# A change to a kernel

A Trainium2 kernel in raw Bass. Each change is traced through the code before it is run; then its result is given, and at the end why.

## The inputs

From the reference program:

~~~python
kernel_name = 'mk_prb_d1_jaxref_r4_e2b38f'
~~~

The reference program's inputs, by name, type and shape:

~~~text
L0_attn_hidden_states: float32 [2, 4096, 512]
L0_attn_Wq: float32 [512, 512]
L0_attn_Wk: float32 [512, 512]
L0_attn_Wv: float32 [512, 512]
L0_attn_Wb: float32 [512, 16]
L0_attn_o_norm_weight: float32 [32]
L0_attn_Wo: float32 [512, 512]
L0_ffn_gate_w: float32 [512, 1536]
L0_ffn_up_w: float32 [512, 1536]
L0_ffn_down_w: float32 [1536, 512]
L0_ffn_gate_scale: float32 [1536]
L0_ffn_up_scale: float32 [1536]
L0_ffn_down_scale: float32 [512]
~~~

## The kernel

This version passes the check below. Parts that the changes do not touch are left out, as marked.

~~~python
import concourse.bass as bass
from concourse import mybir
from contextlib import ExitStack
BATCH, LENGTH, DM = 2, 4096, 512
HEADS, DH = 16, 32
INNER = 1536
P = 128
SPAN_B = 256
SPANS = LENGTH // SPAN_B
TOK = BATCH * SPAN_B
TILES = TOK // P
CHUNK = 32
STEPS = SPAN_B // CHUNK
BC = BATCH * STEPS
QUADS = P // DH
MS = HEADS // QUADS
KT_ = DM // P
IC = INNER // P
# ... lines 19 to 27 left out
FUSE_RING = 4
SPLIT = 11
LOW_FIRST = 4
LOW_AT = {18: 1, 30: 2}
LEAD = 15
OUT_AT = {17: 0, 19: 1, 21: 2, 24: 3}
# ... lines 34 to 39 stand in the diff
    return job if job < JOB_DN + 3 else DENSE - 1
def delta_block_kernel(nc: bass.Bass, x: bass.AP, wq: bass.AP, wk: bass.AP, wv: bass.AP, wb: bass.AP,
                       onw: bass.AP, wo: bass.AP, gate_w: bass.AP, up_w: bass.AP, down_w: bass.AP,
                       gate_s: bass.AP, up_s: bass.AP, down_s: bass.AP, out: bass.AP):
    F32, F16, BF16, I32 = mybir.dt.float32, mybir.dt.float16, mybir.dt.bfloat16, mybir.dt.int32
    ALU = mybir.AluOpType
    ACT = mybir.ActivationFunctionType
    AX = mybir.AxisListType.X
# ... lines 48 to 50 left out
    with ctx:
        def sb(name, shape, dt=F32):
            return ctx.enter_context(nc.sbuf_tensor(name, shape, dt))
        def sem(name):
            return ctx.enter_context(nc.semaphore(name))
        w_hi = sb("w_hi", [P, KT_, 3 * DM + P], F16)
        w_lo = sb("w_lo", [P, KT_, 3 * DM + P], F16)
        wo_hi = sb("wo_hi", [P, MS, DM], F16)
        wo_lo = sb("wo_lo", [P, MS, DM], F16)
        wgu = sb("wgu", [P, KT_, 2 * INNER], F16)
        wd = sb("wd", [P, IC, DM], BF16)
        xs = sb("xs", [P, 2, TILES, DM])
        xt_hi = sb("xt_hi", [P, KT_, TOK], F16)
        xt_lo = sb("xt_lo", [P, KT_, TOK], F16)
        f_hi = sb("f_hi", [P, IC, TOK], F16)
        f_lo = sb("f_lo", [P, IC, TOK], F16)
        sg = sb("sg", [P, 2, TOK])
        fuse = sb("fuse", [P, FUSE_RING, TOK])
# ... lines 69 to 71 left out
        at = sb("at", [P, 2048])
        mt = sb("mt", [P, 2048])
# ... lines 74 to 82 left out
        stats = sb("stats", [P, TILES, 6])
        mv = sb("mv", [P, TILES, 2])
        var_e = sb("var_e", [P, TILES])
# ... lines 86 to 92 stand in the diff
        us = sb("us", [P, IC])
        usf = sb("usf", [P, IC])
        row_inv = sb("row_inv", [P, IC])
        row_fs = sb("row_fs", [P, IC])
        bound = sb("bound", [P, 2 * IC])
        b_a = sb("b_a", [P, IC])
        b_b = sb("b_b", [P, IC])
        ds_row = sb("ds_row", [P, DM])
        onw4 = sb("onw4", [P, 1])
        wb_raw = sb("wb_raw", [P, KT_, HEADS])
# ... lines 103 to 107 left out
        D = [ctx.enter_context(nc.psum_tensor(f"D{b}", [P, 512], F32)) for b in range(4)]
        T = [ctx.enter_context(nc.psum_tensor(f"T{b}", [P, 512], F32)) for b in range(4)]
        kt, pt, vt = (kpv[:, i, :].rearrange("p (n d) -> p n d", d=DH) for i in range(3))
        t_flat = qt[:, :, :].rearrange("p n d -> p (n d)")
        a_nat = at[:, :].rearrange("p (g n s) -> p g n s", g=2, n=32)
        t_prob = t_flat.rearrange("p (g i c) -> p g i c", g=2, i=CHUNK)
        m_prob = mt[:, :].rearrange("p (g j i) -> p g j i", g=2, j=CHUNK)
        tt = mt[:, :].rearrange("p (n t) -> p n t", t=CHUNK)
        xn = at[:, :].rearrange("p (j d) -> p j d", j=TILES)
        o_hi, o_lo = f_hi[:, IC - MS:, :], f_lo[:, IC - MS:, :]
        kq_flat = kq[:, :, :, :].rearrange("p n a t -> p (n a t)")
        o_t = kq_flat[:, 0:2048].rearrange("p (m n) -> p m n", m=MS)
# ... lines 120 to 139 stand in the diff
        var_ready, rstd_ready, xn_ready = sem("var_ready"), sem("rstd_ready"), sem("xn_ready")
        xt_hi_ready, xt_lo_ready = sem("xt_hi_ready"), sem("xt_lo_ready")
        k_raw, q_raw, v_raw, b_raw = sem("k_raw"), sem("q_raw"), sem("v_raw"), sem("b_raw")
        k_sq, q_sq, tb_ready, v_ready = sem("k_sq"), sem("q_sq"), sem("tb_ready"), sem("v_ready")
        ssk_ready, rk_ready, kq_ready = sem("ssk_ready"), sem("rk_ready"), sem("kq_ready")
        m_ready, zero_ready, diag_ready, t_ready = sem("m_ready"), sem("zero_ready"), sem("diag_ready"), sem("t_ready")
        tt_ready, p_ready = sem("tt_ready"), sem("p_ready")
        u_ready, w_ready, r_ready, s_ready = sem("u_ready"), sem("w_ready"), sem("r_ready"), sem("s_ready")
        ws_read, qs_ready, otok_ready = sem("ws_read"), sem("qs_ready"), sem("otok_ready")
        sg_ready, f_ready, fhi_ready, flo_ready = sem("sg_ready"), sem("f_ready"), sem("fhi_ready"), sem("flo_ready")
        dn_ready, acc_ready, wo_added = sem("dn_ready"), sem("acc_ready"), sem("wo_added")
        o_ready, o_sq, sso_ready, ro_ready = sem("o_ready"), sem("o_sq"), sem("sso_ready"), sem("ro_ready")
        ot_ready, ohi_ready, olo_ready = sem("ot_ready"), sem("ohi_ready"), sem("olo_ready")
# ... lines 153 to 164 stand in the diff
            sp.dma_start(pt[:, :, :].rearrange("p n d -> p (n d)").rearrange("p (k c) -> p k c", k=KT_),
                         wo.rearrange("(k p) c -> p k c", p=P)).then_inc(w_loaded[4], 16)
            for h in range(QUADS):
                sp.dma_start(onw4[32 * h:32 * h + 32, :], onw.rearrange("(d o) -> d o", o=1), allow_slow_non_contiguous=True).then_inc(small_loaded, 16)
# ... lines 169 to 187 stand in the diff
            def store_y(span, par):
                for b in range(BATCH):
                    sp.dma_start(out_v[b, span], xs[:, par, 2 * b:2 * b + 2, :]).then_inc(y_stored, 16)
            sp.wait_ge(wo_added, TILES)
            load_x(1, 1)
            with sp.Fori(0, (SPANS - 2) // 2) as it:
                for par in range(2):
                    sp.wait_ge(wo_added, at_span(it, par, TILES, 2 * TILES))
                    sp.nop(nofuse=True)
                    store_y(it * 2 + par, par)
                    sp.wait_ge(y_stored, at_span(it, par, 32, 32))
                    sp.nop(nofuse=True)
                    load_x(it * 2 + (par + 2), par)
            sp.wait_ge(wo_added, TILES * SPANS)
            store_y(SPANS - 2, 0)
            sp.wait_ge(y_stored, 32 * (SPANS - 1))
            load_x(0, 0)
            sp.wait_ge(wo_added, TILES * (SPANS + 1))
            store_y(SPANS - 1, 1)
            sp.wait_ge(y_stored, 32 * SPANS)
            sp.wait_ge(x_loaded, 32 * (SPANS + 1))
        @block.tensor
        def _(pe):
            def quads(out, lhs, rhs, start=True, stop=True):
                for h in range(QUADS):
                    s = slice(32 * h, 32 * h + 32)
                    last = nc.tensor.matmul(out[s], lhs[s], rhs[s], start=start, stop=stop)
                return last
            def transpose_xn(j, bank):
                for k in range(KT_):
                    last = nc.tensor.transpose(D[bank][:, k * P:(k + 1) * P], xn[:, j, k * P:(k + 1) * P], ident[:, :])
                last.then_inc(dense_done, 1)
            def project_out(j, bank):
                n = 0
                for m in range(MS):
                    for o_part, w in ((o_hi, wo_hi), (o_lo, wo_hi), (o_hi, wo_lo)):
                        last = nc.tensor.matmul(D[bank][:, :], o_part[:, m, j * P:(j + 1) * P], w[:, m, :],
                                                start=n == 0, stop=n == 3 * MS - 1)
                        n += 1
                last.then_inc(dense_done, 1)
            pe.wait_ge(consts, 2)
            for j in range(TILES):
                b = XT_BANKS[j]
                pe.wait_ge(xn_ready, j + 1)
# ... lines 232 to 241 stand in the diff
                for par in range(2):
                    def since(per_span, n=0):
                        return at_span(it, par, per_span, n)
                    def take(job):
# ... lines 246 to 258 left out
                        else:
                            half = before - (PROJECTIONS if before < JOB_WO else PROJECTIONS + TILES)
                            pe.wait_ge(f_ready if half % 2 else sg_ready, since(IC, half // 2 + 1))
                        return job % 4
                    pe.wait_ge(xt_lo_ready, since(TILES, TILES))
                    for job in range(PROJECTIONS):
# ... lines 265 to 268 left out
                        for k in range(KT_):
                            for w, xp in ((w_hi, xt_hi), (w_hi, xt_lo), (w_lo, xt_hi)):
                                last = nc.tensor.matmul(D[bank][:, :], w[:, k, cols], xp[:, k, :],
                                                        start=n == 0, stop=n == 3 * KT_ - 1)
                                n += 1
                        last.then_inc(dense_done, 1)
                    def gate_up(half):
                        bank = take(gate_up_job(half))
                        ic, side = divmod(half, 2)
                        c = side * INNER + ic * P
                        for k in range(KT_):
                            nc.tensor.matmul(D[bank][:, :], wgu[:, k, c:c + P], xt_hi[:, k, :], start=k == 0, stop=False)
                            last = nc.tensor.matmul(D[bank][:, :], wgu[:, k, c:c + P], xt_lo[:, k, :],
                                                    start=False, stop=k == KT_ - 1)
                        last.then_inc(dense_done, 1)
                    def gram(g):
# ... lines 285 to 288 left out
                            pe.wait_ge(p_ready, since(8, g - 3))
                        pe.nop(nofuse=True)
                        for n in range(8):
# ... lines 292 to 297 stand in the diff
                    pe.wait_ge(olo_ready, since(1, 1))
                    for j in range(TILES):
                        project_out(j, take(JOB_WO + j))
# ... lines 301 to 303 left out
                    for g in range(8):
# ... lines 305 to 307 left out
                        for n in range(8):
                            pc = 8 * g + n
                            last = quads(T[g % 4][:, 64 * n:64 * n + 64], tt[:, pc, :], kpv[:, 0:3:2, pc * DH:(pc + 1) * DH])
                        last.then_inc(tiled_done, 1)
                        gate_up(16 + g)
                    def down(j, part):
# ... lines 314 to 319 stand in the diff
                                                    start=False, stop=ic == IC - 1)
                        if part == 3:
                            last.then_inc(dense_done, 1)
                    for c in range(STEPS):
# ... lines 324 to 328 left out
                        for b in range(BATCH):
                            for m in range(MS):
                                n, pc = b * MS + m, m * BC + b * STEPS + c
                                last = quads(T[c % 2][:, 64 * n:64 * n + 64], state[:, b, m, :],
                                             kq_flat[:, 64 * pc:64 * pc + 64])
                        last.then_inc(tiled_done, 1)
# ... lines 335 to 341 left out
                        for b in range(BATCH):
                            for m in range(MS):
                                n, pc = b * MS + m, m * BC + b * STEPS + c
                                last = quads(T[2 + c % 2][:, 64 * n:64 * n + 64], vt[:, pc, :],
                                             kpv[:, 0:2, pc * DH:(pc + 1) * DH])
                        last.then_inc(tiled_done, 1)
# ... lines 348 to 353 left out
            two_spans(0)
            with pe.Fori(1, SPANS // 2) as it:
                two_spans(it)
# ... lines 357 to 362 left out
        def _(act):
            def evacuate_xt(j, bank):
                nc.scalar.activation(xt_hi[:, :, j * P:(j + 1) * P], D[bank][:, :].rearrange("p (k n) -> p k n", k=KT_),
# ... lines 366 to 370 left out
            for n, src in enumerate((qt, kt, vt)):
                nc.scalar.activation(w_hi[:, :, n * DM:(n + 1) * DM],
                                     src[:, :, :].rearrange("p n d -> p (n d)").rearrange("p (k c) -> p k c", k=KT_),
# ... lines 374 to 385 stand in the diff
            def o_squares(it, par):
                act.wait_ge(otok_ready, at_span(it, par, 1, 1))
                nc.scalar.activation(flat(pt), o_tok, ACT.Square, scale=q_scale[:, :]).then_inc(o_sq, 1)
# ... lines 389 to 395 stand in the diff
                    def full(job):
                        act.wait_ge(dense_done, since(DENSE, XT_FIRST + done_dense(job) + 1))
                        return job % 4
                    o_squares(it, par)
                    act.wait_ge(k_raw, since(MS, MS))
                    nc.scalar.activation(at[:, :], flat(kt), ACT.Square, scale=w_inv[:, 1:2]).then_inc(k_sq, 1)
                    o_high(it, par)
                    act.wait_ge(v_raw, since(MS, MS))
                    nc.scalar.activation(flat(vt), flat(vt), ACT.Silu, scale=w_inv[:, 2:3]).then_inc(v_ready, 1)
                    act.wait_ge(b_raw, since(1, 1))
                    nc.scalar.activation(tb[:, :, :], bt[:, :, 0:MS].rearrange("p c m -> p m c"), ACT.Tanh,
                                         scale=w_inv[:, 3:4]).then_inc(tb_ready, 1)
                    for m in range(MS):
                        act.wait_ge(q_raw, since(MS, m + 1))
                        nc.scalar.activation(flat(pt)[:, m * TOK:(m + 1) * TOK], flat(qt)[:, m * TOK:(m + 1) * TOK],
                                             ACT.Square, scale=w_inv[:, 0:1]).then_inc(q_sq, 1)
                    def high_part(ic):
                        act.wait_ge(f_ready, since(IC, ic + 1))
                        nc.scalar.activation(f_hi[:, ic, :], fuse[:, ic % FUSE_RING, :], ACT.Copy).then_inc(fhi_ready, 1)
                    def silu_gate(ic):
                        bank = full(gate_up_job(2 * ic))
                        nc.scalar.activation(sg[:, ic % 2, :], D[bank][:, :], ACT.Silu,
                                             scale=gs[:, ic:ic + 1]).then_inc(sg_ready, 1)
                        if ic % 8:
                            high_part(ic - 1)
                    def copy_u(g):
                        act.wait_ge(w_ready, since(8, g + 1))
                        nc.scalar.activation(vt[:, 8 * g:8 * g + 8, :],
                                             T[g % 4][:, :].rearrange("p (n a d) -> p n a d", n=8, a=2)[:, :, 1, :],
                                             ACT.Copy).then_inc(u_ready, 1)
# ... lines 426 to 431 stand in the diff
                            silu_gate(8 + g // 2)
                    high_part(IC - 1)
                    for c in range(STEPS):
                        act.wait_ge(ws_read, since(STEPS, c + 1))
                        nc.scalar.activation(ot_v[:, :, c], T[c % 2][:, :].rearrange("p (b m a t) -> p b m a t", b=BATCH, m=MS, a=2)[:, :, :, 1, :],
                                             ACT.Copy).then_inc(qs_ready, 1)
                        if c == STEPS - 2:
# ... lines 439 to 445 stand in the diff
            o_high(SPANS // 2, 0)
        @block.gpsimd
        def _(pool):
            nc.gpsimd.memset(ident[:, :], 0.0).then_inc(consts, 1)
            pool.wait_ge(consts, 1)
            nc.gpsimd.affine_select(out=ident[:, :], in_=ident[:, :], compare_op=ALU.not_equal, fill=1.0, base=0,
                                    pattern=[[-1, P]], channel_multiplier=1).then_inc(consts, 1)
# ... lines 453 to 459 stand in the diff
                c = causal[32 * h:32 * h + 32, :]
# ... lines 461 to 479 stand in the diff
                        after_last()
                    step(nc.gpsimd.tensor_tensor(newton[:, :], y, y, ALU.mult))
                    after_last()
                    step(nc.gpsimd.tensor_tensor(newton[:, :], newton[:, :], x, ALU.mult))
                    after_last()
                    step(nc.gpsimd.tensor_scalar(newton[:, :], newton[:, :], -0.5, 1.5, ALU.mult, ALU.add))
                    after_last()
                    last = nc.gpsimd.tensor_tensor(y, y, newton[:, :], ALU.mult)
                    if n < NEWTONS - 1:
                        step(last)
                return last
# ... lines 491 to 493 left out
            def o_low(it, par):
                pool.wait_ge(ohi_ready, at_span(it, par, 1, 1))
                nc.gpsimd.tensor_tensor(o_lo, o_t, o_hi, ALU.subtract).then_inc(olo_ready, 1)
            def two_spans(it):
                for par in range(2):
# ... lines 499 to 501 left out
                    def step(ins):
                        ins.then_inc(p_step, 1)
# ... lines 504 to 511 left out
                    def low_part(ic):
                        pool.wait_ge(fhi_ready, since(IC, ic + 1))
                        pool.nop(nofuse=True)
                        nc.gpsimd.tensor_tensor(f_lo[:, ic, :], fuse[:, ic % FUSE_RING, :], f_hi[:, ic, :],
                                                ALU.subtract).then_inc(flo_ready, 1)
# ... lines 517 to 522 left out
                    for s in range(2):
# ... lines 524 to 527 left out
                        for j in range(SPLIT, CHUNK - 1):
# ... lines 529 to 537 left out
                            ins = nc.gpsimd.tensor_tensor(rest, rest, tmp, ALU.subtract)
                            if j < CHUNK - 2:
                                step(ins)
                            else:
                                ins.then_inc(t_ready, 1)
# ... lines 543 to 550 left out
                    def add_down(j):
                        pool.wait_ge(dn_ready, since(TILES, j + 1))
                        pool.nop(nofuse=True)
                        nc.gpsimd.tensor_tensor(xs[:, par, j, :], xs[:, par, j, :], fuse[:, j % 2, :], ALU.add).then_inc(acc_ready, 1)
# ... lines 555 to 562 left out
            def last_step(ins):
                ins.then_inc(p_step, 1)
# ... lines 565 to 570 left out
        def _(dve):
            def layer_norm_stats(j, par):
                return nc.vector.bn_stats(stats[:, j, :], xs[:, par, j, :])
            def layer_norm_apply(j, par):
                return nc.vector.tensor_scalar(xn[:, j, :], xs[:, par, j, :], mv[:, j, 0:1], rstd[:, j:j + 1],
                                               ALU.subtract, ALU.mult)
            def low_xt(j, bank):
                nc.vector.tensor_tensor(xt_lo[:, :, j * P:(j + 1) * P], D[bank][:, :].rearrange("p (k n) -> p k n", k=KT_),
                                        xt_hi[:, :, j * P:(j + 1) * P], ALU.subtract).then_inc(xt_lo_ready, 1)
            done = [0]
            def one(ins):
                ins.then_inc(set_v, 1)
                done[0] += 1
                dve.wait_ge(set_v, done[0])
            dve.wait_ge(x_loaded, 32)
            for j in range(TILES):
                one(layer_norm_stats(j, 0))
            for j in range(TILES):
                one(nc.vector.bn_aggr(mv[:, j, :], stats[:, j, :]))
            nc.vector.tensor_scalar(var_e[:, :], mv[:, :, 1], LN_EPS, None, ALU.add).then_inc(var_ready, 1)
            dve.wait_ge(rstd_ready, 1)
            for j in range(TILES):
                layer_norm_apply(j, 0).then_inc(xn_ready, 1)
# ... lines 594 to 607 stand in the diff
            one(nc.vector.tensor_scalar(amax_e[:, :].bitcast(I32), amax_all[:, :].bitcast(I32), 0x7F800000, None, ALU.bitwise_and))
            one(nc.vector.tensor_scalar(w_scale[:, :].bitcast(I32), amax_e[:, :].bitcast(I32), -1.0, float((254 + 13) << 23),
                                        ALU.mult, ALU.add))
            one(nc.vector.tensor_scalar(w_inv[:, :].bitcast(I32), amax_e[:, :].bitcast(I32), float(13 << 23), None, ALU.subtract))
            one(nc.vector.tensor_scalar(q_scale[:, :], w_inv[:, 0:1], float(DH) ** -0.5, None, ALU.mult))
            nc.vector.tensor_scalar(w_inv[:, 3:4], w_inv[:, 3:4], 0.5, None, ALU.mult).then_inc(scales_ready, 1)
            wb_out = lambda w: w[:, :, 3 * DM:].rearrange("p k (h q) -> p k h q", q=32)[:, :, :, 0:MS]
            wb_in = wb_raw[:, :, :].rearrange("p k (m h) -> p k h m", h=QUADS)
            for k in range(KT_):
                one(nc.vector.tensor_scalar(wb_out(w_hi)[:, k], wb_in[:, k], w_scale[:, 3:4], None, ALU.mult))
            for k in range(KT_):
                ins = nc.vector.scalar_tensor_tensor(wb_out(w_lo)[:, k], wb_in[:, k], w_scale[:, 3:4], wb_out(w_hi)[:, k],
                                                     ALU.mult, ALU.subtract)
            ins.then_inc(proj_ready, 1)
            for n, src in enumerate((qt, kt, vt)):
                dve.wait_ge(hi_ready, n + 1)
# ... lines 624 to 664 stand in the diff
            dve.wait_ge(consts, 3 + QUADS)
            nc.vector.memset(xs[:, 1], 0.0).then_inc(ffn_ready, 1)
            dve.wait_ge(ffn_ready, 1)
            per_token = lambda s: s[:, :].unsqueeze(2).to_broadcast([P, MS * BC, DH])
# ... lines 669 to 674 stand in the diff
                dve.wait_ge(o_sq, at_span(it, par, 1, 1))
                after(step(nc.vector.tensor_reduce(sso[:, :], pt[:, :, :], AX, ALU.add)))
                after(step(nc.vector.scalar_tensor_tensor(sso[:, :], sso[:, :], 1.0 / DH, ssq[:, :], ALU.mult, ALU.add)))
                root_guess(sso[:, :], ro[:, :]).then_inc(sso_ready, 1)
            def o_scale(it, par, step):
# ... lines 680 to 686 stand in the diff
                    steps = [0]
                    def step(ins):
                        ins.then_inc(v_step, 1)
# ... lines 690 to 696 left out
                    def group(t, m):
                        return flat(t)[:, m * TOK:(m + 1) * TOK]
                    def to_tokens(job, dst, ready):
                        bank = full(job)
                        nc.vector.transpose(dst, D[bank][:, :]).then_inc(ready, 1)
                    def to_width(m, side):
                        src = (kt, qt)[side]
                        ins = nc.vector.transpose(kq[:, m * BC:(m + 1) * BC, side, :], group(src, m).rearrange("p (n d) -> p n d", d=DH))
                        if side:
                            ins.then_inc(kq_ready, 1)
                    def q_sum(m):
# ... lines 708 to 713 stand in the diff
                    to_tokens(JOB_K + 2, group(kt, 2), k_raw)
                    to_tokens(JOB_K + 3, group(kt, 3), k_raw)
                    n = o_scale(it, par, step)
                    dve.wait_ge(k_sq, since(1, 1))
                    k_sum = step(nc.vector.tensor_reduce(ssk[:, :], at[:, :].rearrange("p (n d) -> p n d", d=DH), AX, ALU.add))
# ... lines 719 to 722 left out
                    to_tokens(JOB_V + 0, group(vt, 0), v_raw)
                    nc.vector.transpose(kq_flat[:, 0:2048], o_tok).then_inc(ot_ready, 1)
                    for m in range(1, MS):
                        to_tokens(JOB_V + m, group(vt, m), v_raw)
                    dve.wait_ge(rk_ready, since(1, 1))
                    n = step(nc.vector.scalar_tensor_tensor(kt[:, :, :], kt[:, :, :], w_inv[:, 1:2], per_token(rk), ALU.mult, ALU.mult))
                    to_tokens(JOB_B, bt[:, :, :].rearrange("p c q -> p (c q)"), b_raw)
                    after(n)
                    dve.wait_ge(olo_ready, since(1, 1))
                    for m in range(MS):
# ... lines 733 to 738 stand in the diff
                        to_width(m, 1)
                        if m:
                            q_sum(m - 1)
                    q_sum(MS - 1)
                    after(steps[0])
                    step(nc.vector.tensor_scalar(ssq[:, :], ssq[:, :], 1e-24, O_EPS, ALU.max, ALU.mult))
                    def fuse_tile(ic):
                        bank = full(gate_up_job(2 * ic + 1))
                        dve.wait_ge(sg_ready, since(IC, ic + 1))
                        dve.wait_ge(flo_ready, since(IC, max(0, ic + 1 - FUSE_RING)))
                        nc.vector.scalar_tensor_tensor(fuse[:, ic % FUSE_RING, :], D[bank][:, :], usf[:, ic:ic + 1], sg[:, ic % 2, :],
                                                       ALU.mult, ALU.mult).then_inc(f_ready, 1)
                    def read_gram(g):
                        dve.wait_ge(tiled_done, since(TILED, g + 1))
                        both = T[g % 4][:, :].rearrange("p (n a t) -> p n a t", n=8, a=2)
                        n0 = 8 * (g % 4)
                        step(nc.vector.tensor_tensor(a_nat[:, g // 4, n0:n0 + 8, :], both[:, :, 0, :],
                                                     beta[:, 8 * g:8 * g + 8].unsqueeze(2).to_broadcast([P, 8, CHUNK]), ALU.mult))
                        nc.vector.tensor_tensor(pt[:, 8 * g:8 * g + 8, :], both[:, :, 1, :],
                                                causal[:, :].unsqueeze(1).to_broadcast([P, 8, CHUNK]), ALU.mult).then_inc(p_ready, 1)
# ... lines 759 to 763 left out
                    def row_products(s, j):
# ... lines 765 to 767 left out
                        solved[s] = step(nc.vector.tensor_tensor(tmp, m_prob[:, s, j, j + 1:].unsqueeze(2).to_broadcast(shape),
                                                                 t_prob[:, s, j, 0:shape[2]].unsqueeze(1).to_broadcast(shape), ALU.mult))
# ... lines 770 to 783 left out
                    def read_w(g):
                        dve.wait_ge(tiled_done, since(TILED, DONE_UW + g + 1))
                        nc.vector.transpose(kq[:, 8 * g:8 * g + 8, 0, :],
                                            T[g % 4][:, :].rearrange("p (n a d) -> p n a d", n=8, a=2)[:, :, 0, :]).then_inc(w_ready, 1)
                        if g in (2, 4, 6):
                            fuse_tile(7 + g // 2)
                    def add_out(j):
                        bank = full(JOB_WO + j)
                        y = xs[:, 1 - par, j, :]
                        nc.vector.scalar_tensor_tensor(y, D[bank][:, :], w_inv[:, 4:5], y, ALU.mult, ALU.add).then_inc(wo_added, 1)
                    for g in range(8):
# ... lines 795 to 797 left out
                        if g == 3:
                            dve.wait_ge(zero_ready, since(1, 1))
                            for s in range(2):
                                ins = nc.vector.transpose(t_flat[:, 1024 * s:1024 * (s + 1):CHUNK + 1], beta[:, 32 * s:32 * s + 32])
                            ins.then_inc(diag_ready, 1)
# ... lines 803 to 828 left out
                    def read_down(j):
                        bank = full(JOB_DN + j)
                        if j == 0:
                            dve.wait_ge(flo_ready, since(IC, IC))
                        dve.wait_ge(acc_ready, since(TILES, max(0, j - 1)))
                        nc.vector.tensor_tensor(fuse[:, j % 2, :], D[bank][:, :], ds_row[:, :], ALU.mult).then_inc(dn_ready, 1)
                    for c in range(STEPS):
# ... lines 836 to 838 left out
                        nc.vector.transpose(blocks(outer_v), halves(T[c % 2])[:, :, :, 0, :]).then_inc(ws_read, 1)
# ... lines 840 to 843 left out
                        nc.vector.tensor_tensor(u, u, blocks(outer_v), ALU.subtract).then_inc(r_ready, 1)
# ... lines 845 to 852 left out
                        elif c == 2:
# ... lines 854 to 858 left out
                            nc.vector.tensor_scalar(var_e[:, :], mv[:, :, 1], LN_EPS, None, ALU.add).then_inc(var_ready, 1)
# ... lines 860 to 864 left out
                        n = step(nc.vector.transpose(blocks(outer_p), halves(T[2 + c % 2])[:, :, :, 0, :]))
                        after(n)
                        nc.vector.tensor_tensor(state[:, :, :, :], state[:, :, :, :], blocks(outer_p), ALU.add).then_inc(s_ready, 1)
                        dve.wait_ge(qs_ready, since(STEPS, c + 1))
                        nc.vector.tensor_tensor(ot_v[:, :, c], ot_v[:, :, c], halves(T[2 + c % 2])[:, :, :, 1, :],
                                                ALU.add).then_inc(o_ready, 1)
                        if c in (2, 4, 6):
                            read_down(c // 2 - 1)
                        if c == STEPS - 2:
                            for j in range(TILES):
                                dve.wait_ge(xt_hi_ready, since(TILES, TILES + j + 1))
# ... lines 876 to 882 stand in the diff
            count = [0]
            def last_step(ins):
                ins.then_inc(v_step, 1)
# ... lines 886 to 891 left out
            nc.vector.transpose(kq_flat[:, 0:2048], o_tok).then_inc(ot_ready, 1)
            dve.wait_ge(acc_ready, TILES * SPANS)
            for j in range(TILES):
                dve.wait_ge(dense_done, XT_FIRST + SPANS * DENSE + j + 1)
                y = xs[:, 1, j, :]
                nc.vector.scalar_tensor_tensor(y, D[j][:, :], w_inv[:, 4:5], y, ALU.mult, ALU.add).then_inc(wo_added, 1)
# ... lines 898 to 900 left out
def kernel(**inputs):
# ... lines 902 to 911 left out
    out = nc.dram_tensor("out_0_dram", (BATCH, LENGTH, DM), _mybir.dt.float32, kind="ExternalOutput").ap()
# ... lines 913 to 915 left out
~~~

## The check

Each version is built for the chip and then run in the instruction-level simulator with its race detector on. The run must end, and the outputs must be finite and agree with the reference within bounds. A version can fail by a data race, a semaphore race, a deadlock, NaN or inf, wrong values, a read of memory that it has not written, or a refusal by the build. The simulator fills memory that was never written with NaN and refuses most reads of bytes that still belong to an earlier tile. The race detector takes semaphore waits and drains, with what follows from them, as order. Queue order serves between TensorE's matmuls and transposes, except in the row-tile case below; on another engine it does not order a compute instruction's write after an earlier compute instruction's read, whatever the distance. It also counts as data races, when nothing orders them, two engines on one PSUM bank and 32-partition quadrant, reads included; two matmuls from different row tiles of one tiling mode into one bank and quadrant; and two Pool instructions in which different Q7 cores both read or both write the same 16 partitions, the cores being counted from each operand's start partition. A wait on an engine's compute instruction covers its earlier compute instructions. Most reads of SBUF or PSUM bytes last written under another tensor's name are refused, padding included.

## Change 1, to the kernel above

~~~diff
--- before.py
+++ after.py
@@ -34,6 +34,10 @@
 FUSE_AT = {15: 3, 25: 4, 28: 5, 31: 6, 34: 7}
 W_AT = {35: 0, 38: 1, 41: 2}
 NEWTONS = 3
+GU_PIECES, PIECES = 2 * KT_, 2 * KT_ + 4
+V_PIECES = 5
+SQUARE_ORDER = (5, 6, 7, 0, 1, 2, 3, 4)
+UNIT_AT = {0: 4, 1: 5, 2: 6}
 def gate_up_job(half):
     return 13 + half if half < 8 else 17 + half
 def done_dense(job):
@@ -86,7 +90,7 @@
         rstd = sb("rstd", [P, TILES])
         ident = sb("ident", [P, P])
         causal = sb("causal", [P, CHUNK])
-        ones = sb("ones", [P, 1])
+        ones = sb("ones", [P, 1], BF16)
         neg_half = sb("neg_half", [P, MS * BC])
         pos_half = sb("pos_half", [P, IC])
         gs = sb("gs", [P, IC])
@@ -120,20 +124,22 @@
         o_tok = kq_flat[:, 2048:4096]
         u_v = vt[:, :, :].rearrange("p (m b c) d -> p b c m d", m=MS, b=BATCH)
         ot_v = qt[:, :, :].rearrange("p (m b c) t -> p b c m t", m=MS, b=BATCH)
-        sq_acc = f_hi[:, :, :].rearrange("p a b -> p (a b)").bitcast(F32)
-        raw = [kq_flat[:, 0:INNER], kq_flat[:, INNER:2 * INNER]]
-        magic = [at[:, 0:INNER], mt[:, 0:INNER]]
-        vt_flat = vt[:, :, :].rearrange("p n d -> p (n d)")
+        f_f32 = f_hi[:, :, :].rearrange("p a b -> p (a b)").bitcast(F32)
+        raw = [kq_flat[:, 0:INNER], kq_flat[:, INNER:2 * INNER], f_f32[:, 0:INNER], f_f32[:, INNER:2 * INNER]]
+        f_f32 = f_lo[:, :, :].rearrange("p a b -> p (a b)").bitcast(F32)
+        magic = [at[:, 0:INNER], mt[:, 0:INNER], f_f32[:, 0:INNER], f_f32[:, INNER:2 * INNER]]
+        squares = [fuse[:, 2 * i:2 * i + 2, :].rearrange("p a b -> p (a b)").bitcast(BF16)[:, 0:INNER] for i in range(2)]
+        slot = lambda n: n % 2 if n < V_PIECES else 2 + (n - V_PIECES) % 2
         dense_done, tiled_done = sem("dense_done"), sem("tiled_done")
         x_loaded, y_stored = sem("x_loaded"), sem("y_stored")
         w_loaded = [sem(f"w_loaded{n}") for n in range(5)]
         small_loaded = sem("small_loaded")
-        stage_loaded = [sem(f"stage_loaded{n}") for n in range(2)]
-        wd_ready = sem("wd_ready")
+        stage_loaded = [sem(f"stage_loaded{n}") for n in range(4)]
+        v_rounded, p_rounded, wd_ready = sem("v_rounded"), sem("p_rounded"), sem("wd_ready")
         consts = sem("consts")
         amax_ready, amax_summed, scales_ready = sem("amax_ready"), sem("amax_summed"), sem("scales_ready")
         hi_ready, proj_ready = sem("hi_ready"), sem("proj_ready")
-        wgu_ready, sq_ready, sq_added = sem("wgu_ready"), sem("sq_ready"), sem("sq_added")
+        set_p, unit_ready, sq_ready = sem("set_p"), sem("unit_ready"), sem("sq_ready")
         norms_full, bound2_ready, bound_ready, ffn_ready = (
             sem("norms_full"), sem("bound2_ready"), sem("bound_ready"), sem("ffn_ready"))
         set_v = sem("set_v")
@@ -153,12 +159,30 @@
         v_step, p_step = sem("v_step"), sem("p_step")
         def at_span(it, par, per_span, n=0):
             return it * (2 * per_span) + (par * per_span + n)
+        def round_piece(ops, n, one):
+            w, c = raw[slot(n)], magic[slot(n)]
+            one(ops.tensor_tensor(w, w, c, ALU.add))
+            if n < GU_PIECES:
+                dst = wgu[:, n // 2, (n % 2) * INNER:(n % 2 + 1) * INNER]
+            else:
+                ic = 3 * (n - GU_PIECES)
+                dst = wd[:, ic:ic + 3, :].rearrange("p c d -> p (c d)")
+            return ops.tensor_tensor(dst, w, c, ALU.subtract)
         block = ctx.enter_context(nc.Block())
         @block.sync
         def _(sp):
+            def load_piece(n):
+                if n < GU_PIECES:
+                    src, dst = (gate_w, up_w)[n % 2][(n // 2) * P:(n // 2 + 1) * P, :], raw[slot(n)]
+                else:
+                    r = 3 * (n - GU_PIECES) * P
+                    src, dst = down_w[r:r + 3 * P, :].rearrange("(c p) d -> p c d", p=P), raw[slot(n)].rearrange("p (c d) -> p c d", c=3)
+                sp.dma_start(dst, src).then_inc(stage_loaded[slot(n)], 16)
             for b in range(BATCH):
                 sp.dma_start(xs[:, 0, 2 * b:2 * b + 2, :], x_v[b, 0]).then_inc(x_loaded, 16)
             for n, (dst, src) in enumerate(((qt, wq), (kt, wk), (vt, wv))):
+                if n in (0, 2):
+                    load_piece(V_PIECES + n // 2)
                 sp.dma_start(dst[:, :, :].rearrange("p n d -> p (n d)").rearrange("p (k c) -> p k c", k=KT_),
                              src.rearrange("(k p) c -> p k c", p=P)).then_inc(w_loaded[n], 16)
             sp.dma_start(wb_raw[:, :, :], wb.rearrange("(k p) c -> p k c", p=P)).then_inc(w_loaded[3], 16)
@@ -169,19 +193,14 @@
             sp.dma_start(gs[:, :], gate_s.rearrange("(c p) -> p c", p=P), allow_slow_non_contiguous=True).then_inc(small_loaded, 16)
             sp.dma_start(us[:, :], up_s.rearrange("(c p) -> p c", p=P), allow_slow_non_contiguous=True).then_inc(small_loaded, 16)
             sp.dma_start(ds_row[:, :], down_s.partition_broadcast(P)).then_inc(small_loaded, 16)
-            for n in range(12):
-                if n >= 2:
-                    if n - 2 < 8:
-                        sp.wait_ge(wgu_ready, n - 1)
-                    else:
-                        sp.wait_ge(wd_ready, n - 9)
-                if n < 8:
-                    src = (gate_w, up_w)[n % 2][(n // 2) * P:(n // 2 + 1) * P, :]
-                    sp.dma_start(raw[n % 2], src).then_inc(stage_loaded[n % 2], 16)
-                else:
-                    r = 3 * (n - 8) * P
-                    sp.dma_start(raw[n % 2].rearrange("p (c d) -> p c d", c=3),
-                                 down_w[r:r + 3 * P, :].rearrange("(c p) d -> p c d", p=P)).then_inc(stage_loaded[n % 2], 16)
+            load_piece(0)
+            load_piece(1)
+            for i in range(2, PIECES - V_PIECES):
+                sp.wait_ge(p_rounded, i - 1)
+                load_piece(V_PIECES + i)
+                if 3 <= i < V_PIECES + 1:
+                    sp.wait_ge(v_rounded, i - 2)
+                    load_piece(i - 1)
             def load_x(span, par):
                 for b in range(BATCH):
                     sp.dma_start(xs[:, par, 2 * b:2 * b + 2, :], x_v[b, span]).then_inc(x_loaded, 16)
@@ -232,10 +251,12 @@
                 if j == 3:
                     pe.wait_ge(xt_lo_ready, 1)
                 transpose_xn(j, b)
-            pe.wait_ge(sq_added, 8)
-            for c in range(2 * IC):
-                last = nc.tensor.matmul(T[0][:, c:c + 1], sq_acc[:, c * P:(c + 1) * P], ones[:, :], start=True, stop=True)
-            last.then_inc(norms_full, 1)
+            for i, n in enumerate(SQUARE_ORDER):
+                pe.wait_ge(sq_ready, i + 1)
+                for c in range(IC):
+                    last = nc.tensor.matmul(T[0][:, 12 * n + c:12 * n + c + 1], squares[i % 2][:, c * P:(c + 1) * P], ones[:, :],
+                                            start=True, stop=True)
+                last.then_inc(norms_full, 1)
             pe.wait_ge(proj_ready, 5)
             pe.wait_ge(ffn_ready, 1)
             def two_spans(it):
@@ -292,6 +313,7 @@
                             both = kq_flat.rearrange("p (n t) -> p n t", t=2 * CHUNK)[:, 8 * g + n, :]
                             last = quads(T[g % 4][:, 64 * n:64 * n + 64], both[:, 0:CHUNK], both)
                         last.then_inc(tiled_done, 1)
+                    pe.wait_ge(p_rounded, GU_PIECES - V_PIECES)
                     for g in range(8):
                         gram(g)
                         gate_up(g)
@@ -314,6 +336,7 @@
                         bank = (JOB_DN + j) % 4
                         if j == 0:
                             pe.wait_ge(flo_ready, since(IC, 3 * part + 3))
+                            pe.wait_ge(wd_ready, 1)
                         for ic in range(3 * part, 3 * part + 3):
                             nc.tensor.matmul(D[bank][:, :], f_hi[:, ic, j * P:(j + 1) * P], wd[:, ic, :], start=ic == 0, stop=False)
                             last = nc.tensor.matmul(D[bank][:, :], f_lo[:, ic, j * P:(j + 1) * P], wd[:, ic, :],
@@ -374,12 +397,14 @@
                                      ACT.Identity, scale=w_scale[:, n:n + 1]).then_inc(hi_ready, 1)
             nc.scalar.activation(wo_hi[:, :, :], pt[:, :, :].rearrange("p n d -> p (n d)").rearrange("p (k c) -> p k c", k=KT_),
                                  ACT.Identity, scale=w_scale[:, 4:5]).then_inc(hi_ready, 1)
-            act.wait_ge(proj_ready, 5)
-            for n in range(8):
-                act.wait_ge(wgu_ready, n + 1)
-                if n >= 1:
-                    act.wait_ge(sq_added, n)
-                nc.scalar.activation(vt_flat[:, 0:INNER], wgu[:, n // 2, (n % 2) * INNER:(n % 2 + 1) * INNER],
+            for i, n in enumerate(SQUARE_ORDER):
+                if n < V_PIECES:
+                    act.wait_ge(v_rounded, n + 1)
+                else:
+                    act.wait_ge(p_rounded, n - V_PIECES + 1)
+                if i >= 2:
+                    act.wait_ge(norms_full, i - 1)
+                nc.scalar.activation(squares[i % 2], wgu[:, n // 2, (n % 2) * INNER:(n % 2 + 1) * INNER],
                                      ACT.Square).then_inc(sq_ready, 1)
             act.wait_ge(ffn_ready, 1)
             flat = lambda t: t[:, :, :].rearrange("p n d -> p (n d)")
@@ -389,7 +414,7 @@
             def o_high(it, par):
                 act.wait_ge(ot_ready, at_span(it, par, 1, 1))
                 nc.scalar.activation(o_hi, o_t, ACT.Copy).then_inc(ohi_ready, 1)
-            def two_spans(it):
+            def two_spans(it, first=False):
                 for par in range(2):
                     def since(per_span, n=0):
                         return at_span(it, par, per_span, n)
@@ -426,6 +451,11 @@
                     for ic in range(8):
                         silu_gate(ic)
                     high_part(7)
+                    if first and par == 0:
+                        act.wait_ge(p_rounded, PIECES - V_PIECES)
+                        for ic in range(IC):
+                            ins = nc.scalar.activation(wd[:, ic, :], wd[:, ic, :], ACT.Identity, scale=row_inv[:, ic:ic + 1])
+                        ins.then_inc(wd_ready, 1)
                     for g in range(8):
                         copy_u(g)
                         if g % 2 == 0:
@@ -439,7 +469,7 @@
                             for j in range(TILES):
                                 act.wait_ge(dense_done, since(DENSE, XT_FIRST + DONE_XT + j + 1))
                                 evacuate_xt(j, XT_BANKS[j])
-            two_spans(0)
+            two_spans(0, first=True)
             with act.Fori(1, SPANS // 2) as it:
                 two_spans(it)
             o_squares(SPANS // 2, 0)
@@ -453,7 +483,6 @@
             nc.gpsimd.memset(neg_half[:, :], -0.5)
             nc.gpsimd.memset(pos_half[:, :], 0.5)
             nc.gpsimd.memset(ones[:, :], 1.0)
-            nc.gpsimd.memset(sq_acc, 0.0)
             nc.gpsimd.memset(causal[:, :], 1.0).then_inc(consts, 1)
             pool.wait_ge(consts, 3)
             for h in range(QUADS):
@@ -461,19 +490,23 @@
                 nc.gpsimd.affine_select(out=c, in_=c, compare_op=ALU.is_ge, fill=0.0, base=0,
                                         pattern=[[1, CHUNK]], channel_multiplier=-1).then_inc(consts, 1)
                 pool.wait_ge(consts, 4 + h)
+            done = [0]
+            def one(ins):
+                ins.then_inc(set_p, 1)
+                done[0] += 1
+                pool.wait_ge(set_p, done[0])
             pool.wait_ge(var_ready, 1)
             nc.gpsimd.tensor_tensor(rstd[:, :], var_e[:, :], neg_half[:, 0:TILES], ALU.pow).then_inc(rstd_ready, 1)
+            for n in range(V_PIECES, V_PIECES + 2):
+                pool.wait_ge(unit_ready, n - V_PIECES + 1)
+                round_piece(nc.gpsimd, n, one).then_inc(p_rounded, 1)
             pool.wait_ge(amax_ready, 5)
             nc.gpsimd.partition_all_reduce(amax_all[:, :], amax[:, :], P, bass.bass_isa.ReduceOp.absmax).then_inc(amax_summed, 1)
-            for n in range(8):
-                acc = sq_acc[:, (n % 2) * INNER:(n % 2 + 1) * INNER]
-                pool.wait_ge(sq_ready, n + 1)
-                if n:
-                    pool.wait_ge(sq_added, n)
-                nc.gpsimd.tensor_tensor(acc, acc, vt_flat[:, 0:INNER], ALU.add).then_inc(sq_added, 1)
+            for n in range(V_PIECES + 2, PIECES):
+                pool.wait_ge(unit_ready, n - V_PIECES + 1)
+                round_piece(nc.gpsimd, n, one).then_inc(p_rounded, 1)
             pool.wait_ge(bound2_ready, 1)
             nc.gpsimd.tensor_tensor(b_b[:, :], b_a[:, :], pos_half[:, :], ALU.pow).then_inc(bound_ready, 1)
-            pool.wait_ge(ffn_ready, 1)
             def inverse_root(x, y, step, after_last):
                 for n in range(NEWTONS):
                     if n:
@@ -594,14 +627,26 @@
             for j in range(TILES):
                 dve.wait_ge(xt_hi_ready, j + 1)
                 low_xt(j, XT_BANKS[j])
+            def rounding_unit(n):
+                w, c = raw[slot(n)], magic[slot(n)]
+                i = n if n < V_PIECES else n - V_PIECES
+                dve.wait_ge(stage_loaded[slot(n)], 16 * (i // 2 + 1))
+                one(nc.vector.tensor_scalar(c.bitcast(I32), w.bitcast(I32), 0x7F800000, None, ALU.bitwise_and))
+                return nc.vector.tensor_scalar(c, c, 2.0 ** -6, 1.5 * 2.0 ** 20, ALU.max, ALU.mult)
+            def p_unit(i):
+                if i >= 2:
+                    dve.wait_ge(p_rounded, i - 1)
+                rounding_unit(V_PIECES + i).then_inc(unit_ready, 1)
             flat = lambda t: t[:, :, :].rearrange("p n d -> p (n d)")
             one(nc.vector.memset(w_hi[:, :, 3 * DM:], 0.0))
             one(nc.vector.memset(w_lo[:, :, 3 * DM:], 0.0))
-            dve.wait_ge(small_loaded, 16 * 7)
-            dve.wait_ge(w_loaded[4], 16)
-            one(nc.vector.tensor_scalar(flat(pt), flat(pt), onw4[:, :], None, ALU.mult))
             for n, src in enumerate((flat(qt), flat(kt), flat(vt), wb_raw[:, :, :].rearrange("p k c -> p (k c)"), flat(pt))):
+                if n in (0, 2, 4):
+                    p_unit(n // 2)
                 dve.wait_ge(w_loaded[n], 16)
+                if n == 4:
+                    dve.wait_ge(small_loaded, 16 * 7)
+                    one(nc.vector.tensor_scalar(flat(pt), flat(pt), onw4[:, :], None, ALU.mult))
                 nc.vector.tensor_reduce(amax[:, n:n + 1], src, AX, ALU.max, apply_absolute_value=True).then_inc(amax_ready, 1)
             dve.wait_ge(amax_summed, 1)
             one(nc.vector.tensor_scalar(amax_all[:, :], amax_all[:, :], 2.0 ** -100, None, ALU.max))
@@ -624,41 +669,18 @@
                 nc.vector.scalar_tensor_tensor(w_lo[:, :, n * DM:(n + 1) * DM],
                                                flat(src).rearrange("p (k c) -> p k c", k=KT_), w_scale[:, n:n + 1],
                                                w_hi[:, :, n * DM:(n + 1) * DM], ALU.mult, ALU.subtract).then_inc(proj_ready, 1)
+                if n == 2:
+                    p_unit(3)
             dve.wait_ge(hi_ready, 4)
             nc.vector.scalar_tensor_tensor(wo_lo[:, :, :], flat(pt).rearrange("p (k c) -> p k c", k=KT_), w_scale[:, 4:5],
                                            wo_hi[:, :, :], ALU.mult, ALU.subtract).then_inc(proj_ready, 1)
             dve.wait_ge(proj_ready, 5)
-            def round_piece(n):
-                w, c = raw[n % 2], magic[n % 2]
-                dve.wait_ge(stage_loaded[n % 2], 16 * (n // 2 + 1))
-                one(nc.vector.tensor_scalar(c.bitcast(I32), w.bitcast(I32), 0x7F800000, None, ALU.bitwise_and))
-                one(nc.vector.tensor_scalar(c, c, 2.0 ** -6, 1.5 * 2.0 ** 20, ALU.max, ALU.mult))
-                one(nc.vector.tensor_tensor(w, w, c, ALU.add))
-                return w, c
-            for n in range(8):
-                w, c = round_piece(n)
-                nc.vector.tensor_tensor(wgu[:, n // 2, (n % 2) * INNER:(n % 2 + 1) * INNER], w, c, ALU.subtract).then_inc(wgu_ready, 1)
-                dve.wait_ge(wgu_ready, n + 1)
-            dve.wait_ge(norms_full, 1)
-            one(nc.vector.tensor_copy(bound[:, :], T[0][:, 0:2 * IC]))
-            one(nc.vector.tensor_tensor(b_a[:, :], bound[:, 0:IC], bound[:, IC:], ALU.mult))
-            for s in (gs, gs, us, us):
-                one(nc.vector.tensor_tensor(b_a[:, :], b_a[:, :], s[:, :], ALU.mult))
-            nc.vector.tensor_scalar(b_a[:, :], b_a[:, :], float(DM) ** 2, None, ALU.mult).then_inc(bound2_ready, 1)
-            dve.wait_ge(bound_ready, 1)
-            one(nc.vector.tensor_scalar(b_b[:, :], b_b[:, :], 2.0 ** -60, 2.0 ** 100, ALU.max, ALU.min))
-            one(nc.vector.tensor_scalar(b_a[:, :].bitcast(I32), b_b[:, :].bitcast(I32), 0x7F800000, None, ALU.bitwise_and))
-            one(nc.vector.tensor_scalar(row_fs[:, :].bitcast(I32), b_a[:, :].bitcast(I32), -1.0, float((254 + 14) << 23), ALU.mult, ALU.add))
-            one(nc.vector.tensor_scalar(row_inv[:, :].bitcast(I32), b_a[:, :].bitcast(I32), float(14 << 23), None, ALU.subtract))
-            one(nc.vector.tensor_tensor(usf[:, :], us[:, :], row_fs[:, :], ALU.mult))
-            for n in range(8, 12):
-                w, c = round_piece(n)
-                one(nc.vector.tensor_tensor(w, w, c, ALU.subtract))
-                for i in range(3):
-                    ic = 3 * (n - 8) + i
-                    ins = nc.vector.tensor_scalar(wd[:, ic, :], w[:, i * DM:(i + 1) * DM], row_inv[:, ic:ic + 1], None, ALU.mult)
-                ins.then_inc(wd_ready, 1)
-                dve.wait_ge(wd_ready, n - 7)
+            for n in range(V_PIECES):
+                one(rounding_unit(n))
+                round_piece(nc.vector, n, one).then_inc(v_rounded, 1)
+                dve.wait_ge(v_rounded, n + 1)
+                if n in UNIT_AT:
+                    p_unit(UNIT_AT[n])
             one(nc.vector.memset(state[:, :, :, :], 0.0))
             one(nc.vector.memset(qt[:, :, :], 0.0))
             one(nc.vector.memset(ssq[:, :], 1.0))
@@ -669,6 +691,20 @@
             def o_by_token(it, par):
                 dve.wait_ge(o_ready, at_span(it, par, STEPS))
                 nc.vector.transpose(o_tok, flat(qt)).then_inc(otok_ready, 1)
+            def gate_up_bound():
+                dve.wait_ge(norms_full, GU_PIECES)
+                one(nc.vector.tensor_reduce(bound[:, :], T[0][:, 0:2 * IC * KT_].rearrange("p (k c) -> p c k", k=KT_), AX, ALU.add))
+                one(nc.vector.tensor_tensor(b_a[:, :], bound[:, 0:IC], bound[:, IC:], ALU.mult))
+                for s in (gs, gs, us, us):
+                    one(nc.vector.tensor_tensor(b_a[:, :], b_a[:, :], s[:, :], ALU.mult))
+                nc.vector.tensor_scalar(b_a[:, :], b_a[:, :], float(DM) ** 2, None, ALU.mult).then_inc(bound2_ready, 1)
+            def gate_up_scale():
+                dve.wait_ge(bound_ready, 1)
+                one(nc.vector.tensor_scalar(b_b[:, :], b_b[:, :], 2.0 ** -60, 2.0 ** 100, ALU.max, ALU.min))
+                one(nc.vector.tensor_scalar(b_a[:, :].bitcast(I32), b_b[:, :].bitcast(I32), 0x7F800000, None, ALU.bitwise_and))
+                one(nc.vector.tensor_scalar(row_fs[:, :].bitcast(I32), b_a[:, :].bitcast(I32), -1.0, float((254 + 14) << 23), ALU.mult, ALU.add))
+                one(nc.vector.tensor_scalar(row_inv[:, :].bitcast(I32), b_a[:, :].bitcast(I32), float(14 << 23), None, ALU.subtract))
+                one(nc.vector.tensor_tensor(usf[:, :], us[:, :], row_fs[:, :], ALU.mult))
             def root_guess(x, y):
                 return nc.vector.tensor_scalar(y.bitcast(I32), x.bitcast(I32), -0.5, float(0x5F3759DF), ALU.mult, ALU.add)
             def o_sums(it, par, after, step):
@@ -680,7 +716,7 @@
                 dve.wait_ge(ro_ready, at_span(it, par, 1, 1))
                 o3 = o_tok.rearrange("p (n d) -> p n d", d=DH)
                 return step(nc.vector.scalar_tensor_tensor(o3, o3, q_scale[:, :], per_token(ro), ALU.mult, ALU.mult))
-            def two_spans(it):
+            def two_spans(it, first=False):
                 for par in range(2):
                     def since(per_span, n=0):
                         return at_span(it, par, per_span, n)
@@ -708,6 +744,8 @@
                         dve.wait_ge(q_sq, since(MS, m + 1))
                         step(nc.vector.tensor_reduce(ssq[:, m * BC:(m + 1) * BC], pt[:, m * BC:(m + 1) * BC, :], AX, ALU.add))
                     o_by_token(it, par)
+                    if first and par == 0:
+                        gate_up_bound()
                     to_tokens(JOB_K + 0, group(kt, 0), k_raw)
                     to_tokens(JOB_K + 1, group(kt, 1), k_raw)
                     o_sums(it, par, after, step)
@@ -733,6 +771,8 @@
                         to_width(m, 0)
                     dve.wait_ge(tb_ready, since(1, 1))
                     step(nc.vector.tensor_scalar(beta[:, :], tb[:, :, :].rearrange("p m c -> p (m c)"), 0.5, 0.5, ALU.mult, ALU.add))
+                    if first and par == 0:
+                        gate_up_scale()
                     for m in range(MS):
                         to_tokens(JOB_Q + m, group(qt, m), q_raw)
                         dve.wait_ge(q_raw, since(MS, m + 1))
@@ -876,7 +916,7 @@
                                 low_xt(j, XT_BANKS[j])
                     read_down(3)
                     assert steps[0] == V_STEPS, steps
-            two_spans(0)
+            two_spans(0, first=True)
             with dve.Fori(1, SPANS // 2) as it:
                 two_spans(it)
             o_by_token(SPANS // 2, 0)
~~~

### Trace

1. Hunks in order.
- Constants: `GU_PIECES` = 8, `PIECES` = 12, `V_PIECES` = 5, `SQUARE_ORDER`, `UNIT_AT`.
- `ones` becomes BF16.
- Views: `raw[2:4]` lie on `f_hi`, `magic[2:4]` on `f_lo`, `squares` on `fuse`; `slot` is new. Semaphores: four `stage_loaded`, plus `v_rounded`, `p_rounded`, `set_p`, `unit_ready`; `wgu_ready` and `sq_added` go.
- `round_piece` is shared. SP gets `load_piece` and a new load loop.
- PE: norms per piece into `T[0]`, waits on `p_rounded` and `wd_ready`.
- ACT: squares into `squares`, and in the first span the scaling of `wd`.
- Pool: the memset of `sq_acc` and the additions go; it rounds pieces 5 to 11; its `ffn_ready` wait goes.
- DVE: `rounding_unit`, `p_unit`, a moved `onw4` multiply, five pieces rounded, the bound and scale moved into span 0.

2. View sizes. `f_hi` holds 12*512 fp16 = 12288 bytes = 3072 fp32 = 2*1536, so `raw[2]` and `raw[3]` fill it exactly; `f_lo` likewise. Two `fuse` slots hold 1024 fp32 = 2048 bf16, of which 1536 are used. `T[0]` gets columns 0..95. No SBUF tensor is added and `ones` shrinks. All views are of one tensor each, so no foreign name arises.

3. Can the loads starve? Slots: 0,1,0,1,0 for pieces 0..4; 2,3,2,3,2,3,2 for 5..11. SP issues 5, `wq` and `wk`, 6, the other weights, 0, 1 without waiting.
- i=2: `p_rounded` 1, piece 7.
- i=3: `p_rounded` 2, piece 8; `v_rounded` 1, piece 2.
- i=4: `p_rounded` 3, piece 9; `v_rounded` 2, piece 3.
- i=5: `p_rounded` 4, piece 10; `v_rounded` 3, piece 4.
- i=6: `p_rounded` 5, piece 11.

Each slot's previous piece is finished at its reload (piece 7 follows piece 5, piece 2 follows piece 0), so no buffer is overwritten early.

4. DVE against that order. `p_unit(0)` waits `stage_loaded[2]` 16; `p_unit(1)` waits `stage_loaded[3]` 16. `p_unit(2)` (before amax 4) waits `p_rounded` 1 and `stage_loaded[2]` 32. Pool rounds 5 and 6 before `pool.wait_ge(amax_ready, 5)`, so both arrive. `p_unit(3)` waits `p_rounded` 2 and slot 3 at 32: piece 8, whose SP issue needs no `v_rounded`. After `v_rounded` 1, `p_unit(4)` needs `p_rounded` 3 (unit 3 already given, amax done) and piece 9, issued after `v_rounded` 1. After `v_rounded` 2, `p_unit(5)` needs `p_rounded` 4 and piece 10, issued after `v_rounded` 2. After `v_rounded` 3, `p_unit(6)` needs `p_rounded` 5 and slot 2 at 64, piece 11. V piece 3 waits slot 1 at 32 and piece 4 slot 0 at 48, both issued. No cycle.

5. Does `magic[2]` get rewritten under Pool's read? `p_unit(i)` waits `p_rounded` i-1, the piece i-2 of the same slot. Pool reads `raw` after DVE, which waited for the DMA, raised `unit_ready`; order is transitive. The in-place add is waited on by `one` before the subtract. Closed.

6. Squares. ACT at i=0,1,2 waits `p_rounded` 1,2,3 for pieces 5,6,7; at i=3..7 `v_rounded` 1..5. It rewrites `squares[i % 2]` after `norms_full` i-1, which is piece i-2 read by PE. At i=7 it waits 6. PE waits `sq_ready` i+1. Progress is mutual with distance two.

7. Is `ones` ordered before PE? PE itself waits only `consts` 2, and `ones` is set after that. The removed `sq_added` wait used to cover it. Now ACT's first square follows `p_rounded` 1, a Pool instruction later than the memset, and PE follows `sq_ready` 1. Covered. Both matmul operands are bf16, output fp32 PSUM: legal.

8. Norm layout: column 12n+c with n = 2k+side is 24k+12*side+c. The view `"p (k c) -> p c k"` with k=4 gives c=24 and sums over k; gate is 0..11, up 12..23, as `bound` expects. The Trainium skill's PSUM page says a first-matmul flag clears bits and not data over the bank, so earlier columns survive; none of these accumulates.

9. `T[0]` sharing: DVE reads after `norms_full` 8. PE's next `T[0]` writes are the gram matmuls, which read `kq` built by DVE after `gate_up_bound` in program order; the gram's wait lines are left out, but its operands come only through that later DVE work. The projections between use `D`.

10. Removed `pool.wait_ge(ffn_ready, 1)`: Pool now enters the spans after `bound2_ready`, raised by DVE in span 0, later than `ffn_ready`. Is there a cycle? `gate_up_bound` stands before `o_sums`; its wait needs PE norms, which precede PE's `ffn_ready` wait. Pool then raises `bound_ready` and proceeds to the roots. `gate_up_scale` waits `bound_ready`, available. The counters use `one`, so `V_STEPS` is unchanged.

11. Riskiest alias: `o_hi` starts at fp32 index 2048 of `f_hi`, inside `raw[3]`. DVE enters span 0 having seen only `p_rounded` 5, so pieces 10 and 11 may still be running. ACT's `o_high` waits `ot_ready` 1; that transpose follows `o_scale`, which waits `ro_ready` 1. That root is Pool work after all rounding. So `o_hi` is safe. Pool's own `o_low` write into `f_lo`, where queue order would not suffice after its earlier read, waits `ohi_ready`, which descends from the same chain. `high_part` and `low_part` come later through `f_ready` and `fhi_ready`.

12. `fuse` reuse: `fuse_tile` on DVE follows its `norms_full` 8 wait, so ACT's writes and PE's reads are done.

13. `kq_flat` and `at`: V pieces end with `dve.wait_ge(v_rounded, n + 1)`; `o_by_token` overwrites `raw[1]` afterwards. `at` was `xn`; the `xt_hi_ready` waits, after PE's transposes, precede the rounding. `pt` is multiplied after `w_loaded[4]` and `small_loaded` 112 (4+3 DMAs), with `one` before the reduction.

14. `wd`. Pool writes pieces 8..11 (`p_rounded` 4..7), ACT waits 7. `row_inv` is written in `gate_up_scale`, before the Q transposes; ACT waited `q_raw` first. PE waits `wd_ready` 1 at `j == 0`, and the last of 12 activations raises it. ACT at that point needs only `f_ready` 8, no down matmul. The call order of `down` is left out; the `j == 0` guard already carried `flo_ready`.

15. Values. Adding 1.5*2^20 times the exponent leaves a unit of 2^-3 of it, so four significant bits: exact in bf16. `row_inv` is a power of two, so scaling in place is exact. Bf16 squares move only the bound slightly, which sets a power-of-two scale.

16. `wgu` before `gate_up`: `p_rounded` 3 plus `ffn_ready`, which follows `v_rounded` 5. Closed.

17. Weighing: no fault was met. The riskiest access is ACT's first `o_high` write over `raw[3]` while Pool may be on piece 10; the `ro_ready` wait in `o_scale`, ahead of `ot_ready`, closes it. Residual doubt lies in the lines left out around gram and `down`. The forecast is a pass.

Verdict before the run: it passes the check (chance of passing: 88 in 100).

### Result

The version passed the check.

## Why change 1 passed

A near version deadlocked:

~~~text
DeadlockException: Deadlock detected!
simulate(): machine quiescent with 53 timeline(s) still parked — deadlock:
  core 0 I-10059: parked on SemWait { wait: SyncWait { sync_type: semaphore, id: 113, ant_name: Some("stage_loaded3"), wait_mode: sem_ge_imm, wait_value: Some(32), wait_reg: None }, receive_overhead_ns: 7 }
  core 0 I-239: parked on SemWait { wait: SyncWait { sync_type: semaphore, id: 125, ant_name: Some("sq_ready"), wait_mode: sem_ge_imm, wait_value: Some(4), wait_reg: None }, receive_overhead_ns: 29 }
[cut]
~~~

From that version to this one:

~~~diff
--- before.py
+++ after.py
@@ -194,12 +194,12 @@
             sp.dma_start(us[:, :], up_s.rearrange("(c p) -> p c", p=P), allow_slow_non_contiguous=True).then_inc(small_loaded, 16)
             sp.dma_start(ds_row[:, :], down_s.partition_broadcast(P)).then_inc(small_loaded, 16)
-            for i in range(PIECES - V_PIECES):
-                if i >= 2:
-                    sp.wait_ge(p_rounded, i - 1)
-                    load_piece(V_PIECES + i)
-                if i < V_PIECES:
-                    if i >= 2:
-                        sp.wait_ge(v_rounded, i - 1)
-                    load_piece(i)
+            load_piece(0)
+            load_piece(1)
+            for i in range(2, PIECES - V_PIECES):
+                sp.wait_ge(p_rounded, i - 1)
+                load_piece(V_PIECES + i)
+                if 3 <= i < V_PIECES + 1:
+                    sp.wait_ge(v_rounded, i - 2)
+                    load_piece(i - 1)
             def load_x(span, par):
                 for b in range(BATCH):
~~~

The likeliest break is SP's load order: one queue feeds both DVE's and Pool's pieces. SP blocks at each `sp.wait_ge`, so a load must not stand behind a wait that needs that same load. That rule follows from the code.

DVE reaches `p_unit(3)` before its first `round_piece`. It waits there for `stage_loaded[3]` at 32, the load of piece 8. Here SP issues piece 8 at i=3 after only `p_rounded` 2, which Pool gives for pieces 5 and 6. `sp.wait_ge(v_rounded, i - 2)` comes after that load. Pieces 9, 10 and 11 then stand behind `v_rounded` 1, 2 and 3, each raised before the `p_unit` that needs the piece.

In the near version, i=2 issued piece 7 and then waited `v_rounded` 1 before piece 2, with piece 8 behind it at i=3. `v_rounded` 1 comes only after `p_unit(3)`, which closes the cycle. The message shows one side of that cycle, `stage_loaded3` awaited at 32, and a consequence of it, `sq_ready` awaited at 4; SP's own wait is not among the printed lines. Pieces 5, 6 and 7 give three squares; the fourth needs `v_rounded` 1.

Reuse stays safe: piece 2 still waits for piece 0's rounding, and piece 8 for piece 6's.

The trace in hindsight. The forecast was right. Steps 3 and 4 decided it: they list SP's issue order and find that piece 8 "needs no `v_rounded`", the very point where the near version hung.

Step 7, "PE itself waits only `consts` 2", is false: PE also waits `xn_ready`, which follows `rstd_ready`, a Pool instruction after the memset of `ones`.

Step 14, "needs only `f_ready` 8", is false: `silu_gate` also waits `dense_done`.

Step 15, "Bf16 squares move only the bound slightly", is likely false: a four-bit significand squared has at most eight bits, which bf16 holds.

Steps 9, 11 and 14 lean on left-out lines (the gram waits, the `ro_ready` increment, the calls of `down`). The pass settles these doubts for the simulator; a chip run was not run.

To carry over. When one in-order DMA issuer feeds two consumers with a gate per buffer, list its loads and waits in order and check that no load a consumer needs stands behind a wait which that consumer satisfies only later.
